# A change to a kernel

A Trainium2 kernel in raw Bass. Each change is traced through the code before it is run; then its result is given, and at the end why.

## The kernel

This version passes the check below. Parts that the changes do not touch are left out, as marked.

~~~python
import concourse.bass as bass
from concourse import mybir
from contextlib import ExitStack
F32 = mybir.dt.float32
BF16 = mybir.dt.bfloat16
ALU = mybir.AluOpType
ACT = mybir.ActivationFunctionType
AX = mybir.AxisListType
P = 128
C = 256
CK = C // P
CH = 512
TT = CH // P
HEADS, KVH, HD = 16, 4, 16
REP = HEADS // KVH
KW = KVH * HD
NE = 8
DI, DS, DTR = 512, 16, 16
# ... lines 19 to 23 left out
class Phase:
# ... lines 25 to 28 left out
    def sb(self, name, shape, dtype=F32):
        return self.ctx.enter_context(self.nc.sbuf_tensor(f"{self.tag}_{name}", shape, dtype))
    def sem(self, name):
        self.sems.append(self.nc.alloc_semaphore(f"{self.tag}_{name}"))
# ... lines 33 to 44 left out
def hold(eng, sem, value, passed):
    eng.wait_ge(sem, value)
    eng.sem_inc(passed, 1)
# ... lines 48 to 51 left out
def make_constants(nc, ident):
    with Phase(nc, "const") as ph:
        made = ph.sem("made")
        with nc.Block() as block:
            @block.gpsimd
            def _(pool):
                nc.gpsimd.memset(ident[:, :], 0.0).then_inc(made, 1)
                pool.wait_ge(made, 1)
                nc.gpsimd.affine_select(out=ident[:, :], in_=ident[:, :], compare_op=ALU.not_equal, fill=1.0,
                                        base=0, pattern=[[-1, P]], channel_multiplier=1).then_inc(made, 1)
                pool.wait_ge(made, 2)
def ffn_in(nc, tag, psum, ident, x, t_out, qp, kp, v_out, w_norm, wqT, wkT, wvT, B, S):
    NC = S // CH
    n_chunks = B * NC
    STORES = 16 * (TT + 3 * (CK + 1))
    with Phase(nc, tag) as ph:
        sb, sem = ph.sb, ph.sem
# ... lines 69 to 93 left out
        with nc.Block() as block:
            @block.sync
            def _(sp):
# ... lines 97 to 101 left out
                def chunk(i, last):
# ... lines 103 to 113 left out
                    for part, done in enumerate((high, mid, low)):
                        sp.wait_ge(done, 2 * (i + 1))
                        for m in range(CK):
                            heads = bass.ds(b * HEADS + m * (P // HD), P // HD)
                            sp.dma_start(qp[heads, part, :, token], q3[:, part, m, :]).then_inc(stored, 16)
# ... lines 119 to 123 left out
            def _(dve):
                def norm(i):
# ... lines 126 to 128 left out
                    hold(dve, stats, 2 * TT * i + TT, dve_passed)
# ... lines 130 to 143 left out
                    for t in range(TT):
                        nc.vector.tensor_scalar(tn[:, t, :], xs[:, t, :], mv[:, t, 0:1], rs[:, 0, t:t + 1],
                                                ALU.subtract, ALU.mult).then_inc(t_ready, 1)
# ... lines 147 to 151 left out
                def split(i):
                    dve.wait_ge(q_ps, i + 1)
                    dve.wait_ge(high, 2 * i + 1)
                    nc.vector.tensor_tensor(qr[:, :, :], psum[:, 2:4, :], q3[:, 0, :, :], ALU.subtract).then_inc(rest, 1)
                    dve.wait_ge(high, 2 * i + 2)
                    nc.vector.tensor_tensor(kr[:, :], psum[0:KW, 4, :], k3[:, 0, :], ALU.subtract).then_inc(rest, 1)
                    dve.wait_ge(stored, STORES * i)
                    dve.wait_ge(mid, 2 * i + 1)
                    nc.vector.tensor_tensor(q3[:, 2, :, :], qr[:, :, :], q3[:, 1, :, :], ALU.subtract).then_inc(low, 1)
                    dve.wait_ge(mid, 2 * i + 2)
                    nc.vector.tensor_tensor(k3[:, 2, :], kr[:, :], k3[:, 1, :], ALU.subtract).then_inc(low, 1)
                norm(0)
                def chunk(i, last):
                    if not last:
                        norm(i + 1)
                    split(i)
                looped(dve, n_chunks, chunk)
            @block.tensor
            def _(pe):
                pe.wait_ge(w_in, 64)
                def chunk(i, last):
                    pe.wait_ge(aT_sb, CK * i)
                    for t in range(TT):
                        pe.wait_ge(a_ready, TT * i + t + 1)
                        for k in range(CK):
                            ins = nc.tensor.transpose(psum[:, k, t * P:(t + 1) * P], an[:, t, k * P:(k + 1) * P],
                                                      ident[:, :])
                    ins.then_inc(aT_ps, 1)
# ... lines 180 to 182 left out
                    for m in range(CK):
                        for k in range(CK):
                            ins = nc.tensor.matmul(psum[:, 2 + m, :], wq[:, k, m * P:(m + 1) * P], aT[:, k, :],
                                                   start=k == 0, stop=k == CK - 1)
                    ins.then_inc(q_ps, 1)
                    for k in range(CK):
                        ins = nc.tensor.matmul(psum[0:KW, 4, :], wk[:, k, :], aT[:, k, :],
                                               start=k == 0, stop=k == CK - 1)
                    ins.then_inc(k_ps, 1)
                    for t in range(TT):
                        for k in range(CK):
                            ins = nc.tensor.matmul(psum[:, 5, t * KW:(t + 1) * KW], aT[:, k, t * P:(t + 1) * P],
                                                   wv[:, k, :], start=k == 0, stop=k == CK - 1)
                    ins.then_inc(v_ps, 1)
                looped(pe, n_chunks, chunk)
            @block.scalar
            def _(act):
# ... lines 200 to 204 left out
                def chunk(i, last):
                    act.wait_ge(aT_ps, i + 1)
                    act.wait_ge(v_ps, i)
                    for k in range(CK):
                        nc.scalar.activation(aT[:, k, :], psum[:, k, :], ACT.Copy, scale=wn[:, k:k + 1]).then_inc(aT_sb, 1)
# ... lines 210 to 213 left out
                    nc.scalar.activation(q3[:, 0, :, :], psum[:, 2:4, :], ACT.Copy).then_inc(high, 1)
                    act.wait_ge(k_ps, i + 1)
                    nc.scalar.activation(k3[:, 0, :], psum[0:KW, 4, :], ACT.Copy).then_inc(high, 1)
                    act.wait_ge(v_ps, i + 1)
                    nc.scalar.activation(vs[:, :, :], psum[:, 5, 0:TT * KW].rearrange("p (t n) -> p t n", n=KW),
                                         ACT.Copy).then_inc(v_ready, 1)
                    act.wait_ge(rest, 2 * i + 1)
                    nc.scalar.activation(q3[:, 1, :, :], qr[:, :, :], ACT.Copy).then_inc(mid, 1)
                    act.wait_ge(rest, 2 * i + 2)
                    nc.scalar.activation(k3[:, 1, :], kr[:, :], ACT.Copy).then_inc(mid, 1)
                root(0)
                looped(act, n_chunks, chunk)
PARTS = 6 * HD
SROWS = PARTS + 3
VW = 32
NEG = -3.0e38
def attention(nc, tag, psum, ident, qp, kp, v_in, ao, B, S):
# ... lines 231 to 237 stand in the diff
    NB = len(blocks)
    pieces = []
    for i in range(NT_Q):
        for c in range(0, i + 1, TT):
            w = min(TT, i + 1 - c) * P
            per = CH // w
            pieces += [(i, c, w, range(h, h + per)) for h in range(0, REP, per)]
    NP = len(pieces)
    PB = 4
    LAG = 2
    E0, PV0 = 1, PB - 1
    def diag(s):
        qb, kb = blocks[s]
# ... lines 251 to 295 stand in the diff
        K = [sb(f"k{p}", [SROWS, S], BF16) for p in range(NBUF)]
        V = [sb(f"v{p}", [P, S // P, VW]) for p in range(NBUF)]
        E = sb("e", [P, PB, REP, CH])
        O = sb("o", [P, CH])
        on = sb("on", [P, TT, REP, HD])
# ... lines 301 to 310 stand in the diff
        sp_passed, pool_passed, pe_passed = sem("sp_passed"), sem("pool_passed"), sem("pe_passed")
        s_ps, e_ready, masked, pv = sem("s_ps"), sem("e_ready"), sem("masked"), sem("pv")
        o_sb, oT_ps, recip, normed, stored = sem("o_sb"), sem("oT_ps"), sem("recip"), sem("normed"), sem("stored")
        BANK_O = 4
        LOADS = 160
        N_MADE = 3 * NBUF + 2
        def phase_steps(eng, step):
            step(0, 0, True)
            with eng.Fori(0, (N - 1) // NBUF) as j:
                for r in range(1, NBUF + 1):
                    step(j * NBUF + r, r % NBUF, False)
        with nc.Block() as block:
            @block.sync
            def _(sp):
                def load(it, par):
                    q, k, v = Q[par], K[par], V[par]
                    row = 0
                    for n in (3, 2, 1):
                        src = qp[bass.ds(it * REP, REP), 0:n, :, :]
                        sp.dma_start(q[row:row + n * HD, :, :], src.rearrange("h p d t -> (p d) h t")).then_inc(loaded[par], 16)
                        for r in range(n):
                            sp.dma_start(k[row + r * HD:row + (r + 1) * HD, :],
                                         kp[bass.ds(it, 1), 3 - n, :, :].rearrange("o d t -> (o d) t")).then_inc(loaded[par], 16)
# ... lines 334 to 343 stand in the diff
                    sp.dma_start(ao[bass.ds(b * S + qb * CH, CH), bass.ds(g * REP * HD, REP * HD)]
                                 .rearrange("(t p) c -> p t c", p=P),
                                 on[:, :, :, :].rearrange("p t h d -> p t (h d)")).then_inc(stored, 16)
# ... lines 347 to 365 stand in the diff
            def _(pool):
                pool.wait_ge(made, N_MADE)
                nc.gpsimd.affine_select(out=mask[:, :], in_=mask[:, :], compare_op=ALU.is_ge, fill=NEG, base=0,
                                        pattern=[[-1, P]], channel_multiplier=1).then_inc(made, 1)
                def step(it, par, first):
                    for s in range(NB):
                        if diag(s) >= 0:
                            off = diag(s) * P
                            hold(pool, e_ready, E0 + 2 * (it * NB + s + 1), pool_passed)
                            part = E[:, s % PB, :, off:off + P]
                            nc.gpsimd.affine_select(out=part, in_=part, compare_op=ALU.is_ge, fill=0.0, base=0,
                                                    pattern=[[0, REP], [1, P]], channel_multiplier=-1).then_inc(masked, 1)
                phase_steps(pool, step)
            @block.tensor
# ... lines 380 to 421 stand in the diff
                    pe.wait_ge(e_ready, E0 + 2 * (it * NB + s + 1))
                    if diag(s) >= 0:
                        n_diag = sum(diag(z) >= 0 for z in range(s + 1))
                        pe.wait_ge(masked, it * NQB * TT + n_diag)
                    if kb == 0:
                        pe.wait_ge(o_sb, it * NQB + qb)
                    for h in range(REP):
                        ins = nc.tensor.matmul(psum[32 * h:32 * h + VW, BANK_O, off:CH], V[par][:, kb, :],
# ... lines 430 to 453 stand in the diff
                            ins = nc.tensor.matmul(psum[:, h, off:CH], k[:, kb * P:(kb + 1) * P],
# ... lines 455 to 502 stand in the diff
                        for hp in range(2):
                            act.wait_ge(s_ps, 2 * (it * NB + s) + hp + 1)
                            if hp == 0:
                                act.wait_ge(pv, PV0 + it * NB + s - PB + 1)
                            nc.scalar.activation(E[:, s % PB, 2 * hp:2 * hp + 2, off:CH], psum[:, 2 * hp:2 * hp + 2, off:CH],
                                                 ACT.Exp, scale=HD ** -0.5).then_inc(e_ready, 1)
                        if s >= LAG and closes(s - LAG):
# ... lines 510 to 519 stand in the diff
                    act.wait_ge(oT_ps, it * NQB + qb)
                    nc.scalar.activation(O[:, :], psum[:, BANK_O, :], ACT.Copy).then_inc(o_sb, 1)
                phase_steps(act, step)
                output(N - 1, NB - 1)
            @block.vector
            def _(dve):
                for p in range(NBUF):
                    nc.vector.memset(V[p][:, :, HD:VW], 0.0).then_inc(made, 1)
                    nc.vector.memset(K[p][PARTS:SROWS, :], 1.0).then_inc(made, 1)
                dve.wait_ge(made, 2 * NBUF)
                for p in range(NBUF):
# ... lines 531 to 558 stand in the diff
                    dve.wait_ge(stored, 16 * (it * NQB + qb))
                    nc.vector.tensor_tensor(on[:, :, :, :], o[:, :, :, 0:HD],
# ... lines 561 to 584 stand in the diff
    ADDED0 = 6
    with Phase(nc, tag) as ph:
        sb, sem = ph.sb, ph.sem
        aos = sb("aos", [P, TT, C])
        ts = sb("ts", [P, TT, C])
        xs = [sb(f"xs{p}", [P, TT, C]) for p in range(2)]
        h = [sb(f"h{p}", [P, TT, C]) for p in range(2)]
        un = sb("un", [P, TT, C])
        aT = sb("aT", [P, CK, CH])
        uT = [sb(f"uT{p}", [P, CK, CH]) for p in range(2)]
# ... lines 595 to 616 left out
        BANK_A, BANK_O, BANK_L, BANKS_E = 0, 2, 2, (4, 5, 6, 7)
# ... lines 618 to 624 left out
        with nc.Block() as block:
            @block.sync
            def _(sp):
                def load(i, par, first=False):
                    if not first:
                        hold(sp, aT_ps, i, sp_passed)
                        hold(sp, h_ready, 2 * i, sp_passed)
                    sp.dma_start(aos[:, :, :], rows(ao, i)).then_inc(at_in, 16)
                    sp.dma_start(ts[:, :, :], rows(t_in, i)).then_inc(at_in, 16)
                    if not first:
# ... lines 635 to 642 left out
                def step(i, par, nxt):
                    if nxt:
# ... lines 645 to 650 left out
            def _(pool):
# ... lines 652 to 657 left out
            def _(pe):
                pe.wait_ge(w_in, 80)
                def project(i):
                    pe.wait_ge(at_in, 32 * (i + 1))
                    pe.wait_ge(uT_sb, CK * i)
                    for t in range(TT):
                        for k in range(CK):
                            ins = nc.tensor.transpose(psum[:, BANK_A + k, t * P:(t + 1) * P],
                                                      aos[:, t, k * P:(k + 1) * P], ident[:, :])
                    ins.then_inc(aT_ps, 1)
                    pe.wait_ge(aT_sb, CK * (i + 1))
                    pe.wait_ge(l_sb, i)
                    for t in range(TT):
                        o = psum[:, BANK_O + t // 2, (t % 2) * C:(t % 2 + 1) * C]
                        for k in range(CK):
                            ins = nc.tensor.matmul(o, aT[:, k, t * P:(t + 1) * P], wo[:, k, :],
                                                   start=k == 0, stop=k == CK - 1)
                        if t % 2:
                            ins.then_inc(o_ps, 1)
                def gate(i, par):
                    for t in range(TT):
                        pe.wait_ge(u_ready, TT * i + t + 1)
                        for k in range(CK):
                            ins = nc.tensor.transpose(psum[:, BANK_A + k, t * P:(t + 1) * P],
                                                      un[:, t, k * P:(k + 1) * P], ident[:, :])
                    ins.then_inc(uT_ps, 1)
                    pe.wait_ge(uT_sb, CK * (i + 1))
                    for t in range(TT):
                        for k in range(CK):
                            ins = nc.tensor.matmul(psum[:, BANK_L, t * NE:(t + 1) * NE], uT[par][:, k, t * P:(t + 1) * P],
                                                   wg[:, k, :], start=k == 0, stop=k == CK - 1)
                    ins.then_inc(l_ps, 1)
                def experts(i, par, tiles):
                    for t in tiles:
                        for e in range(NP):
                            n = t * NP + e
                            pe.wait_ge(added, ADDED0 + TT * NE * i + 2 * (n - 3))
                            for k in range(CK):
                                ins = nc.tensor.matmul(psum[:, BANKS_E[n % 4], :], uT[par][:, k, t * P:(t + 1) * P],
                                                       we[:, k, 2 * e:2 * e + 2, :], start=k == 0, stop=k == CK - 1)
                            ins.then_inc(e_ps, 1)
                project(0)
                gate(0, 0)
                def step(i, par, nxt):
                    if nxt:
                        project(i + 1)
                    experts(i, par, range(0, TT - 1))
                    if nxt:
# ... lines 706 to 709 left out
            def _(act):
                act.wait_ge(w_in, 80)
                def first(i, par):
                    act.wait_ge(aT_ps, i + 1)
                    act.wait_ge(o_ps, 2 * i)
                    for k in range(CK):
                        nc.scalar.activation(aT[:, k, :], psum[:, BANK_A + k, :], ACT.Copy).then_inc(aT_sb, 1)
# ... lines 717 to 726 left out
                    if not (isinstance(i, int) and i < 2):
                        act.wait_ge(e_ps, TT * NP * (i - 1))
                    for k in range(CK):
                        nc.scalar.activation(uT[par][:, k, :], psum[:, BANK_A + k, :], ACT.Copy, scale=wn[:, k:k + 1]).then_inc(uT_sb, 1)
# ... lines 731 to 733 left out
                first(0, 0)
                def step(i, par, nxt):
                    if nxt:
                        first(i + 1, 1 - par)
                phase_steps(act, step)
            @block.vector
            def _(dve):
# ... lines 741 to 743 left out
                def normalise(i, par):
                    for n in range(2):
                        dve.wait_ge(o_ps, 2 * i + n + 1)
                        dve.wait_ge(at_in, 32 * (i + 1))
                        nc.vector.tensor_tensor(h[par][:, 2 * n:2 * n + 2, :],
                                                psum[:, BANK_O + n, :].rearrange("p (t c) -> p t c", t=2),
                                                ts[:, 2 * n:2 * n + 2, :], ALU.add).then_inc(h_ready, 1)
                    dve.wait_ge(squares, TT * (i + 1))
                    nc.vector.tensor_scalar(va[:, :], ss[:, :], 1.0 / C, 1e-6, ALU.mult, ALU.add).then_inc(small, 1)
                    dve.wait_ge(small, i + 1)
                    nc.vector.reciprocal(ri[:, :], va[:, :]).then_inc(inv_var, 1)
                    dve.wait_ge(roots, i + 1)
                    dve.wait_ge(uT_ps, i)
                    for t in range(TT):
                        nc.vector.tensor_scalar(un[:, t, :], h[par][:, t, :], rs[:, t:t + 1], None, ALU.mult).then_inc(u_ready, 1)
                def choose(i, par):
                    done = [0]
                    def did(ins):
                        ins.then_inc(gated, 1)
# ... lines 763 to 770 left out
                    did(nc.vector.reduce_max(best[:, :], lg[:, :, :], AX.X))
                    did(nc.vector.tensor_copy(sel[:, :, :], best[:, :].unsqueeze(2).to_broadcast([P, TT, NE])))
                    did(nc.vector.tensor_tensor(dl[:, :, :], lg[:, :, :], sel[:, :, :], ALU.subtract))
# ... lines 774 to 817 left out
def mamba_in(nc, tag, psum, ident, x, base, xp, zs, w_norm, b_norm, inT, B, S):
    NC = S // CH
    n_chunks = B * NC
    with Phase(nc, tag) as ph:
        sb, sem = ph.sb, ph.sem
# ... lines 823 to 840 left out
        with nc.Block() as block:
            @block.sync
            def _(sp):
# ... lines 844 to 867 left out
            def _(dve):
# ... lines 869 to 907 left out
            def _(pe):
                pe.wait_ge(w_in, 48)
                def chunk(i, last):
                    pe.wait_ge(aT_sb, CK * i)
                    for t in range(TT):
                        pe.wait_ge(a_ready, TT * i + t + 1)
                        for k in range(CK):
                            ins = nc.tensor.transpose(psum[:, k, t * P:(t + 1) * P], an[:, t, k * P:(k + 1) * P],
# ... lines 916 to 918 left out
                    for m in range(DM):
                        for half, bank, read, made in ((0, 2, x_ready, x_ps), (1, 4, z_ready, z_ps)):
                            if not (isinstance(i, int) and i == 0 and m < 2):
                                pe.wait_ge(read, DM * i + m - 1)
                            at = half * DI + m * P
                            for k in range(CK):
                                ins = nc.tensor.matmul(psum[:, bank + m % 2, :], wi[:, k, at:at + P], aT[:, k, :],
# ... lines 926 to 934 left out
            def _(act):
# ... lines 936 to 954 left out
def mamba_scan(nc, tag, psum, ident, reverse, xp, zs, y_other, y_out, conv_w, conv_b, xprojT, dtT, dt_b, a_log, d_w, B, S):
    NC = S // CH
    N = B * NC
    BC = 2 * DS
# ... lines 959 to 961 left out
    BANK_A = 4
# ... lines 963 to 971 left out
        sb, sem = ph.sb, ph.sem
# ... lines 973 to 1021 left out
                def store(i):
                    hold(sp, y_ready, DM * (i + 1), sp_passed)
                    sp.dma_start(cols(y_out, place(i)), yo[:, :, :]).then_inc(stored, 16)
# ... lines 1025 to 1162 left out
                    def split(at):
                        act.wait_ge(xp_ps, i + 1)
                        act.wait_ge(bc_rest, i)
                        nc.scalar.activation(xd[:, :], psum[0:BC + DTR, at, :], ACT.Copy).then_inc(xd_sb, 1)
                        act.wait_ge(xd_sb, i + 1)
                        nc.scalar.activation(bc[par][0:BC, :], xd[0:BC, :], ACT.Copy).then_inc(bc_high, 1)
# ... lines 1169 to 1254 left out
                    def split():
                        dve.wait_ge(bc_high, i + 1)
                        nc.vector.tensor_tensor(rest[:, :], xd[0:BC, :], bc[par][0:BC, :], ALU.subtract).then_inc(bc_rest, 1)
                        dve.wait_ge(bc_rest, i + 1)
                        nc.vector.tensor_copy(mid0[:, :], rest[:, :]).then_inc(made, 1)
# ... lines 1260 to 1326 left out
        sb, sem = ph.sb, ph.sem
# ... lines 1328 to 1331 left out
        w_in, loaded = sem("w_in"), [sem("loaded_even"), sem("loaded_odd")]
# ... lines 1333 to 1378 left out
def macaron_block(nc, x, out, f, m, B, S):
    NT, N = B * S, B * S // CH
# ... lines 1381 to 1391 left out
        psum = ctx.enter_context(nc.psum_tensor("psum", [P, 8, CH], F32))
        ident = ctx.enter_context(nc.sbuf_tensor("ident", [P, P], F32))
# ... lines 1394 to 1400 left out
        for tag, reverse, other, to in (("f", False, None, y), ("r", True, y, yz)):
# ... lines 1402 to 1405 left out
def kernel(**inputs):
# ... lines 1407 to 1410 left out
    B, S, _ = a["L0_attn_x"].shape
    turned = lambda w: np.ascontiguousarray(np.swapaxes(w, -1, -2))
# ... lines 1413 to 1428 left out
    aps = {}
    for part, arrays in (("", data), ("f_", ffn), ("m_", mamba)):
        aps[part] = {k: nc.dram_tensor(f"in_{part}{k}", w.shape, mybir.dt.from_np(w.dtype), kind="ExternalInput").ap()
                     for k, w in arrays.items()}
# ... lines 1433 to 1437 left out
~~~

## The check

Each version is built for the chip and then run in the instruction-level simulator with its race detector on. The run must end, and the outputs must be finite and agree with the reference within bounds. A version can fail by a data race, a semaphore race, a deadlock, NaN or inf, wrong values, a read of memory that it has not written, or a refusal by the build. The simulator fills memory that was never written with NaN and refuses most reads of bytes that still belong to an earlier tile. The race detector takes semaphore waits and drains, with what follows from them, as order. Queue order serves between TensorE's matmuls and transposes, except in the row-tile case below; on another engine it does not order a compute instruction's write after an earlier compute instruction's read, whatever the distance. It also counts as data races, when nothing orders them, two engines on one PSUM bank and 32-partition quadrant, reads included; two matmuls from different row tiles of one tiling mode into one bank and quadrant; and two Pool instructions in which different Q7 cores both read or both write the same 16 partitions, the cores being counted from each operand's start partition. A wait on an engine's compute instruction covers its earlier compute instructions. Most reads of SBUF or PSUM bytes last written under another tensor's name are refused, padding included.

## Change 1, to the kernel above

~~~diff
--- before.py
+++ after.py
@@ -231,7 +231,6 @@
     NT_Q = S // P
     NQB = S // CH
     N = B * KVH
-    MROWS = REP * NT_Q
     NBUF = 3
     assert N > 1 and (N - 1) % NBUF == 0
     blocks = [(qb, kb) for qb in range(NQB) for kb in range(TT * (qb + 1))]
@@ -251,45 +250,71 @@
         return kb - TT * qb
     def closes(s):
         return s >= 0 and blocks[s][1] == TT * (blocks[s][0] + 1) - 1
-    M_END = NB - 5 if NB >= 10 else 1
-    M_TURN = M_END
-    M_MID = M_TURN + 1
-    span = [CH - max(diag(s), 0) * P + 64 for s in range(NB)]
-    cost = [w * len(heads) + 90 for _, _, w, heads in pieces]
-    before = [0]
-    for s in range(NB):
-        due = sum(cost) * sum(span[:s + 1]) / sum(span[:M_END])
-        n = before[-1]
-        while n < NP and sum(cost[:n + 1]) <= due + 1:
-            n += 1
-        before.append(n)
-    assert before[M_END] == NP
-    share = [pieces[before[s]:before[s + 1]] for s in range(NB)]
-    uses = []
-    for s in range(NB):
-        uses += [("piece", n) for n in range(before[s], before[s + 1])]
+    HALF = NT_Q // 2
+    MR = REP * HALF
+    NP0 = sum(i < HALF for i, _, _, _ in pieces)
+    s_half = next(s for s in range(NB) if blocks[s][0] == NQB // 2)
+    D = max(1, s_half - 4)
+    width = [CH - max(diag(s), 0) * P for s in range(NB)]
+    def back_close(s):
         back = s - LAG - 1
         if back >= 0 and closes(back):
-            uses += [("out", blocks[back][0])]
-        elif back < 0 and closes(NB + back):
-            uses += [("out", NQB - 1)]
-        uses += [("max", 0)] * (s == M_TURN)
-    uses += [("gap", 0)] * (-len(uses) % 3)
-    place = {use: n for n, use in enumerate(uses)}
-    turn_bank = lambda use: 5 + place[use] % 3
+            return blocks[back][0]
+        if back < 0 and closes(NB + back):
+            return NQB - 1
+        return None
+    def spread(todo, steps, beside):
+        work = [w * len(heads) + 64 for _, _, w, heads in (pieces[n] for n in todo)]
+        room = [7 * width[s] + 400 for s in steps]
+        total, got, cum, out = sum(work) + sum(beside[s] for s in steps), 0, 0, []
+        used = 0
+        for k, s in enumerate(steps):
+            used += beside[s]
+            due = total * sum(room[:k + 1]) / sum(room)
+            n = got
+            while n < len(todo) and used + work[n] <= due + 1:
+                used += work[n]
+                n += 1
+            if s == steps[-1]:
+                n = len(todo)
+            out.append(todo[got:n])
+            got = n
+        return out
+    beside = [900 * (back_close(s) is not None) for s in range(NB)]
+    steps = list(range(NB))
+    turned = [0]
+    for s in steps:
+        turned.append(turned[-1] + 7 * width[s] + 400)
+    T = NP - NP * turned[D] // turned[NB]
+    assert NP0 < T < NP
+    head = spread(list(range(T)), steps[D:], beside)
+    tails = {False: spread(list(range(T, NP)), steps[:D], beside), True: spread(list(range(NP0, NP)), steps[:D], beside)}
+    F0 = D + next(k for k, todo in enumerate(head) if NP0 - 1 in todo)
+    TURN1, TURN0 = D, max(F0, D) + 1
+    assert TURN0 + 1 < NB
+    def share(first, s):
+        return [("tail", n) for n in tails[first][s]] if s < D else [("head", n) for n in head[s - D]]
+    U = {}
+    for first in (False, True):
+        uses = []
+        for s in range(NB):
+            uses += share(first, s)
+            qb = back_close(s)
+            if qb is not None and not (first and s <= LAG):
+                uses += [("out", qb)]
+            uses += [("max", 1)] * (s == TURN1) + [("max", 0)] * (s == TURN0)
+        U[first] = [("gap", 0)] * (-len(uses) % 3) + uses
+    place = {first: {use: n for n, use in enumerate(U[first])} for first in U}
+    turn_bank = lambda first, use: 5 + place[first][use] % 3
     def out_of(it, qb):
         return it - 1 if qb == NQB - 1 else it
-    def used_before(it, use):
-        n = place[use] - 3
-        for _ in range(len(uses)):
-            at, kind = (it, uses[n]) if n >= 0 else (it - 1, uses[n + len(uses)])
-            early = isinstance(it, int) and ((kind[0] == "out" and out_of(at, kind[1]) < 0) or at < -1 or (at == -1 and kind[0] == "out"))
-            if kind[0] != "gap" and not early:
-                return at, kind
-            n -= 3
-            if n < -len(uses):
-                return None
-        return None
+    def used_before(first, it, use):
+        n = place[first][use] - 3
+        if n >= 0 and U[first][n][0] != "gap":
+            return it, U[first][n]
+        if first:
+            return None
+        return it - 1, U[False][-3:][place[first][use] % 3]
     with Phase(nc, tag) as ph:
         sb, sem = ph.sb, ph.sem
         Q = [sb(f"q{p}", [SROWS, REP, S], BF16) for p in range(NBUF)]
@@ -301,10 +326,10 @@
         rec = sb("rec", [P, TT, REP])
         mask = sb("mask", [P, P], BF16)
         identb = sb("identb", [P, P], BF16)
-        mx = sb("mx", [P, REP, NT_Q, NQB])
-        nm = sb("nm", [P, MROWS])
-        m3 = sb("m3", [MROWS, 3, P], BF16)
-        mr = sb("mr", [MROWS, P])
+        mx = sb("mx", [P, REP, 2, HALF, NQB])
+        nm = sb("nm", [P, REP, HALF])
+        m3 = sb("m3", [MR, 3, P], BF16)
+        mr = sb("mr", [MR, P])
         made, loaded = sem("made"), [sem(f"loaded{p}") for p in range(NBUF)]
         m_ps, m_red, n_max, mT_ps = sem("m_ps"), sem("m_red"), sem("n_max"), sem("mT_ps")
         m_high, m_rest, m_mid, m_low, m_in = sem("m_high"), sem("m_rest"), sem("m_mid"), sem("m_low"), sem("m_in")
@@ -334,10 +359,11 @@
                         row += n * HD
                     sp.dma_start(v[:, :, 0:HD], v_in[bass.ds(it, 1), :, :].rearrange("o (n p) d -> p (o n) d", p=P)
                                  ).then_inc(loaded[par], 16)
-                def put_maxima(it, par):
+                def put_maxima(it, par, g):
                     for p_ in range(3):
-                        sp.wait_ge((m_high, m_mid, m_low)[p_], it + 1)
-                        sp.dma_start(Q[par][PARTS + p_:PARTS + p_ + 1, :, :], m3[:, p_, :]).then_inc(m_in, 16)
+                        sp.wait_ge((m_high, m_mid, m_low)[p_], 2 * it + g + 1)
+                        sp.dma_start(Q[par][PARTS + p_:PARTS + p_ + 1, :, g * HALF * P:(g + 1) * HALF * P], m3[:, p_, :]
+                                     ).then_inc(m_in, 16)
                 def store(it, qb):
                     b, g = it // KVH, it % KVH
                     sp.wait_ge(normed, it * NQB + qb + 1)
@@ -347,19 +373,24 @@
                 sp.wait_ge(made, N_MADE + 1)
                 for it in range(NBUF - 1):
                     load(it, it)
-                put_maxima(0, 0)
+                put_maxima(0, 0, 0)
                 def step(it, par, first):
                     if not first:
                         store(it - 1, NQB - 1)
                         hold(sp, pv, PV0 + it * NB, sp_passed)
                     load((it + 2) % N, (par + 2) % NBUF)
-                    for qb in range(NQB - 1):
-                        store(it, qb)
-                    put_maxima(it + 1, (par + 1) % NBUF)
+                    for s in range(NB):
+                        if s == TURN1 + 1:
+                            put_maxima(it, par, 1)
+                        if s == TURN0 + 1:
+                            put_maxima(it + 1, (par + 1) % NBUF, 0)
+                        qb = back_close(s)
+                        if qb is not None and qb < NQB - 1:
+                            store(it, qb)
                 phase_steps(sp, step)
                 store(N - 1, NQB - 1)
                 sp.wait_ge(stored, 16 * NQB * N)
-                sp.wait_ge(m_in, 48 * (N + 1))
+                sp.wait_ge(m_in, 48 * (2 * N + 1))
                 for p in range(NBUF):
                     sp.wait_ge(loaded[p], LOADS * len(range(p, N + 2, NBUF)))
             @block.gpsimd
@@ -380,42 +411,41 @@
             def _(pe):
                 pe.sem_inc(pv, PV0)
                 pe.wait_ge(made, N_MADE + 1)
-                def bank_is_free(it, use):
-                    found = used_before(it, use)
+                def bank_is_free(first, it, use):
+                    found = used_before(first, it, use)
                     if found is None:
                         return
                     at, (kind, n) = found
-                    if kind == "piece":
+                    if kind == "tail":
+                        pe.wait_ge(m_red, at * NP + n + 1)
+                    elif kind == "head":
                         pe.wait_ge(m_red, (at + 1) * NP + n + 1)
                     elif kind == "out":
                         pe.wait_ge(normed, out_of(at, n) * NQB + n + 1)
                     elif kind == "max":
-                        pe.wait_ge(m_high, at + 2)
-                        pe.wait_ge(m_rest, at + 2)
-                def maxima(it, par, first, todo, beside=True):
+                        pe.wait_ge(m_high, 2 * (at + 1 - n) + n + 1)
+                        pe.wait_ge(m_rest, 2 * (at + 1 - n) + n + 1)
+                def maximum(par, n, turn):
                     q, k = Q[par], K[par]
-                    if first == 0 and todo:
-                        pe.wait_ge(loaded[par], LOADS * (it // NBUF + 1))
-                    for n, (i, c, w, heads) in enumerate(todo, first):
-                        turn = turn_bank(("piece", n))
-                        if beside:
-                            bank_is_free(it - 1, ("piece", n))
-                        else:
-                            same = [j for j in range(n) if turn_bank(("piece", j)) == turn]
-                            if same:
-                                pe.wait_ge(m_red, same[-1] + 1)
-                        for j, h in enumerate(heads):
-                            at = psum[:, turn, j * w:(j + 1) * w]
-                            is_diag = c + TT > i
-                            ins = nc.tensor.matmul(at, q[0:PARTS, h, i * P:(i + 1) * P], k[0:PARTS, c * P:c * P + w],
-                                                   start=True, stop=not is_diag)
-                            if is_diag:
-                                ins = nc.tensor.matmul(psum[:, turn, (j + 1) * w - P:(j + 1) * w], identb[:, :], mask[:, :],
-                                                       start=False, stop=True)
-                        ins.then_inc(m_ps, 1)
-                def turn_maxima(it):
-                    hold(pe, n_max, it + 1, pe_passed)
-                    nc.tensor.transpose(psum[0:MROWS, turn_bank(("max", 0)), 0:P], nm[:, :], ident[:, :]).then_inc(mT_ps, 1)
+                    i, c, w, heads = pieces[n]
+                    for j, h in enumerate(heads):
+                        at = psum[:, turn, j * w:(j + 1) * w]
+                        is_diag = c + TT > i
+                        ins = nc.tensor.matmul(at, q[0:PARTS, h, i * P:(i + 1) * P], k[0:PARTS, c * P:c * P + w],
+                                               start=True, stop=not is_diag)
+                        if is_diag:
+                            ins = nc.tensor.matmul(psum[:, turn, (j + 1) * w - P:(j + 1) * w], identb[:, :], mask[:, :],
+                                                   start=False, stop=True)
+                    ins.then_inc(m_ps, 1)
+                def maxima(first, it, par, todo):
+                    for kind, n in todo:
+                        if (kind, n) == ("head", 0):
+                            pe.wait_ge(loaded[(par + 1) % NBUF], LOADS * ((it + 1) // NBUF + 1))
+                        bank_is_free(first, it, (kind, n))
+                        maximum(par if kind == "tail" else (par + 1) % NBUF, n, turn_bank(first, (kind, n)))
+                def turn_maxima(it, g, turn):
+                    hold(pe, n_max, 2 * it + g + 1, pe_passed)
+                    nc.tensor.transpose(psum[0:MR, turn, 0:P], nm[:, :, :].rearrange("p h i -> p (h i)"), ident[:, :]).then_inc(mT_ps, 1)
                 def weighted(it, par, s):
                     qb, kb = blocks[s]
                     off = max(diag(s), 0) * P
@@ -430,24 +460,29 @@
                                                E[:, s % PB, h, off:CH], start=kb == 0, stop=closes(s),
                                                tile_position=(0, 32 * h))
                     ins.then_inc(pv, 1)
-                def turn_output(it, qb, at):
+                def turn_output(it, qb, turn):
                     pe.wait_ge(o_sb, it * NQB + qb + 1)
-                    if at is not None:
-                        bank_is_free(at, ("out", qb))
-                    for t in range(TT):
-                        ins = nc.tensor.transpose(psum[:, turn_bank(("out", qb)), t * P:(t + 1) * P], O[:, t * P:(t + 1) * P], ident[:, :])
+                    for t in range(TT):
+                        ins = nc.tensor.transpose(psum[:, turn, t * P:(t + 1) * P], O[:, t * P:(t + 1) * P], ident[:, :])
                     ins.then_inc(oT_ps, 1)
-                for s in range(NB):
-                    maxima(0, 0, before[s], share[s], beside=False)
-                turn_maxima(0)
+                pe.wait_ge(loaded[0], LOADS)
+                for n in range(NP0):
+                    if n >= 3:
+                        pe.wait_ge(m_red, n - 2)
+                    maximum(0, n, 5 + n % 3)
+                turn_maxima(0, 0, 5)
+                pe.wait_ge(m_high, 1)
+                pe.wait_ge(m_rest, 1)
                 def step(it, par, first):
                     q, k = Q[par], K[par]
-                    nxt = (par + 1) % NBUF
                     last = (par + 2) % NBUF
-                    pe.wait_ge(m_in, 48 * (it + 1))
                     for s in range(NB):
                         qb, kb = blocks[s]
                         off = max(diag(s), 0) * P
+                        if s == 0:
+                            pe.wait_ge(m_in, 48 * (2 * it + 1))
+                        if s == s_half:
+                            pe.wait_ge(m_in, 48 * (2 * it + 2))
                         def score(h):
                             if h % 2 == 0:
                                 pe.wait_ge(e_ready, E0 + 2 * (it * NB + s) + h // 2 - 1)
@@ -455,48 +490,51 @@
                                                    q[:, h, qb * CH + off:(qb + 1) * CH], start=True, stop=True)
                             if h % 2:
                                 ins.then_inc(s_ps, 1)
-                        cut = [before[s] + len(share[s]) * n // 4 for n in range(5)]
+                        todo = share(first, s)
+                        cut = [len(todo) * n // 4 for n in range(5)]
                         def some_maxima(n):
-                            maxima(it + 1, nxt, cut[n], pieces[cut[n]:cut[n + 1]])
+                            maxima(first, it, par, todo[cut[n]:cut[n + 1]])
                         score(0)
                         score(1)
                         some_maxima(0)
                         score(2)
+                        some_maxima(1)
                         score(3)
-                        some_maxima(1)
                         some_maxima(2)
                         if s >= LAG:
                             weighted(it, par, s - LAG)
                         elif not first:
                             weighted(it - 1, last, NB + s - LAG)
                         some_maxima(3)
-                        back = s - LAG - 1
-                        if back >= 0 and closes(back):
-                            turn_output(it, blocks[back][0], it)
-                        elif back < 0 and closes(NB + back) and not first:
-                            turn_output(it - 1, NQB - 1, it)
-                        if s == M_TURN:
-                            bank_is_free(it, ("max", 0))
-                            turn_maxima(it + 1)
+                        out = back_close(s)
+                        if out is not None and not (first and s <= LAG):
+                            bank_is_free(first, it, ("out", out))
+                            turn_output(out_of(it, out), out, turn_bank(first, ("out", out)))
+                        if s == TURN1:
+                            bank_is_free(first, it, ("max", 1))
+                            turn_maxima(it, 1, turn_bank(first, ("max", 1)))
+                        if s == TURN0:
+                            bank_is_free(first, it, ("max", 0))
+                            turn_maxima(it + 1, 0, turn_bank(first, ("max", 0)))
                 phase_steps(pe, step)
                 for s in range(NB - LAG, NB):
                     weighted(N - 1, (N - 1) % NBUF, s)
-                pe.wait_ge(m_red, (N + 1) * NP)
-                pe.wait_ge(m_rest, N + 1)
+                pe.wait_ge(m_red, N * NP + T)
+                pe.wait_ge(m_rest, 2 * N + 1)
                 pe.wait_ge(normed, N * NQB - 1)
-                turn_output(N - 1, NQB - 1, None)
+                turn_output(N - 1, NQB - 1, 5)
             @block.scalar
             def _(act):
-                def split_high(it):
-                    act.wait_ge(mT_ps, it + 1)
-                    act.wait_ge(m_in, 48 * it)
-                    nc.scalar.activation(m3[:, 0, :], psum[0:MROWS, turn_bank(("max", 0)), 0:P], ACT.Copy).then_inc(m_high, 1)
-                def split_middle(it):
-                    act.wait_ge(m_rest, it + 1)
+                def split_high(it, g, turn):
+                    act.wait_ge(mT_ps, 2 * it + g + 1)
+                    act.wait_ge(m_in, 48 * (2 * it + g))
+                    nc.scalar.activation(m3[:, 0, :], psum[0:MR, turn, 0:P], ACT.Copy).then_inc(m_high, 1)
+                def split_middle(it, g):
+                    act.wait_ge(m_rest, 2 * it + g + 1)
                     nc.scalar.activation(m3[:, 1, :], mr[:, :], ACT.Copy).then_inc(m_mid, 1)
                 act.sem_inc(e_ready, E0)
-                split_high(0)
-                split_middle(0)
+                split_high(0, 0, 5)
+                split_middle(0, 0)
                 def step(it, par, first):
                     for s in range(NB):
                         off = max(diag(s), 0) * P
@@ -510,10 +548,14 @@
                             output(it, s - LAG)
                         elif s < LAG and closes(NB + s - LAG) and not first:
                             output(it - 1, NB + s - LAG)
-                        if s == M_TURN:
-                            split_high(it + 1)
-                        if s == M_MID:
-                            split_middle(it + 1)
+                        if s == TURN1:
+                            split_high(it, 1, turn_bank(first, ("max", 1)))
+                        if s == TURN1 + 1:
+                            split_middle(it, 1)
+                        if s == TURN0:
+                            split_high(it + 1, 0, turn_bank(first, ("max", 0)))
+                        if s == TURN0 + 1:
+                            split_middle(it + 1, 0)
                 def output(it, s):
                     qb = blocks[s][0]
                     act.wait_ge(pv, PV0 + it * NB + s + 1)
@@ -531,28 +573,29 @@
                     nc.vector.memset(V[p][:, :, HD:HD + 1], 1.0).then_inc(made, 1)
                 nc.vector.memset(mask[:, :], 0.0).then_inc(made, 1)
                 nc.vector.tensor_copy(identb[:, :], ident[:, :]).then_inc(made, 1)
-                nc.vector.memset(mx[:, :, :, :], NEG).then_inc(recip, 1)
-                def reduce(it, first, todo):
-                    for n, (i, c, w, heads) in enumerate(todo, first):
-                        dve.wait_ge(m_ps, it * NP + n + 1)
-                        if n == 0:
-                            dve.wait_ge(n_max, it)
-                        nc.vector.reduce_max(mx[:, heads[0]:heads[-1] + 1, i, c // TT],
-                                             psum[:, turn_bank(("piece", n)), 0:len(heads) * w].rearrange("p (h w) -> p h w", w=w),
-                                             AX.X).then_inc(m_red, 1)
-                def negate(it):
-                    dve.wait_ge(m_red, (it + 1) * NP)
-                    dve.wait_ge(mT_ps, it)
-                    nc.vector.tensor_reduce(nm[:, :], mx[:, :, :, :].rearrange("p h i c -> p (h i) c"), AX.X, ALU.max,
-                                            negate=True).then_inc(n_max, 1)
-                def split(it):
-                    dve.wait_ge(m_high, it + 1)
-                    nc.vector.tensor_tensor(mr[:, :], psum[0:MROWS, turn_bank(("max", 0)), 0:P], m3[:, 0, :], ALU.subtract).then_inc(m_rest, 1)
-                    dve.wait_ge(m_mid, it + 1)
+                nc.vector.memset(mx[:, :, :, :, :], NEG).then_inc(recip, 1)
+                def reduce(it, n, turn):
+                    i, c, w, heads = pieces[n]
+                    dve.wait_ge(m_ps, it * NP + n + 1)
+                    if n == 0 and not (isinstance(it, int) and it == 0):
+                        dve.wait_ge(n_max, 2 * it - 1)
+                    if n == NP0:
+                        dve.wait_ge(n_max, 2 * it)
+                    nc.vector.reduce_max(mx[:, heads[0]:heads[-1] + 1, i // HALF, i % HALF, c // TT],
+                                         psum[:, turn, 0:len(heads) * w].rearrange("p (h w) -> p h w", w=w),
+                                         AX.X).then_inc(m_red, 1)
+                def negate(it, g):
+                    dve.wait_ge(m_red, it * NP + (NP if g else NP0))
+                    dve.wait_ge(mT_ps, 2 * it + g)
+                    nc.vector.tensor_reduce(nm[:, :, :], mx[:, :, g, :, :], AX.X, ALU.max, negate=True).then_inc(n_max, 1)
+                def split(it, g, turn):
+                    dve.wait_ge(m_high, 2 * it + g + 1)
+                    nc.vector.tensor_tensor(mr[:, :], psum[0:MR, turn, 0:P], m3[:, 0, :], ALU.subtract).then_inc(m_rest, 1)
+                    dve.wait_ge(m_mid, 2 * it + g + 1)
                     nc.vector.tensor_tensor(m3[:, 2, :], mr[:, :], m3[:, 1, :], ALU.subtract).then_inc(m_low, 1)
-                def normalise(it, qb):
+                def normalise(it, qb, turn):
                     dve.wait_ge(oT_ps, it * NQB + qb + 1)
-                    o = psum[:, turn_bank(("out", qb)), :].rearrange("p (t h d) -> p t h d", t=TT, h=REP)
+                    o = psum[:, turn, :].rearrange("p (t h d) -> p t h d", t=TT, h=REP)
                     dve.wait_ge(normed, it * NQB + qb)
                     nc.vector.reciprocal(rec[:, :, :], o[:, :, :, HD]).then_inc(recip, 1)
                     dve.wait_ge(recip, it * NQB + qb + 2)
@@ -561,24 +604,27 @@
                                             rec[:, :, :].unsqueeze(3).to_broadcast([P, TT, REP, HD]), ALU.mult
                                             ).then_inc(normed, 1)
                 dve.wait_ge(recip, 1)
-                for s in range(NB):
-                    reduce(0, before[s], share[s])
-                negate(0)
-                split(0)
+                for n in range(NP0):
+                    reduce(0, n, 5 + n % 3)
+                negate(0, 0)
+                split(0, 0, 5)
                 def step(it, par, first):
                     for s in range(NB):
-                        reduce(it + 1, before[s], share[s])
-                        back = s - LAG - 1
-                        if back >= 0 and closes(back):
-                            normalise(it, blocks[back][0])
-                        elif back < 0 and closes(NB + back) and not first:
-                            normalise(it - 1, NQB - 1)
-                        if s == M_END - 1:
-                            negate(it + 1)
-                        if s == M_MID:
-                            split(it + 1)
+                        for kind, n in share(first, s):
+                            reduce(it if kind == "tail" else it + 1, n, turn_bank(first, (kind, n)))
+                        out = back_close(s)
+                        if out is not None and not (first and s <= LAG):
+                            normalise(out_of(it, out), out, turn_bank(first, ("out", out)))
+                        if s == D - 1:
+                            negate(it, 1)
+                        if s == F0:
+                            negate(it + 1, 0)
+                        if s == TURN1 + 1:
+                            split(it, 1, turn_bank(first, ("max", 1)))
+                        if s == TURN0 + 1:
+                            split(it + 1, 0, turn_bank(first, ("max", 0)))
                 phase_steps(dve, step)
-                normalise(N - 1, NQB - 1)
+                normalise(N - 1, NQB - 1, 5)
 def ffn_out(nc, tag, psum, ident, ao, t_in, x, x_out, w_norm, woT, gateT, expT, n_chunks):
     NP = NE // 2
     GATE = 13
~~~

### Trace

1. Hunks in order.
- Planning: `M_TURN`, `M_MID` and `before` go. `HALF`, `MR`, `NP0`, `D`, `spread`, `T`, `F0`, `TURN1`, `TURN0`, `U` and `used_before(first, it, use)` come. They set the rotation over banks 5, 6 and 7.
- Buffers: `mx`, `nm`, `m3` and `mr` are halved or split by group g.
- SP: `put_maxima(it, par, g)` writes half of the columns, and stores and puts interleave by s. `m_in` now counts 48 per half.
- PE: `maximum`, `maxima`, `turn_maxima(it, g, turn)` and `bank_is_free` with tail, head, out and max kinds. A prologue handles `NP0` pieces, and a second `m_in` wait stands at `s_half`.
- ACT: `split_high` and `split_middle` run twice per step.
- DVE: `reduce`, `negate(it, g)`, `split(it, g, turn)` and `normalise(it, qb, turn)` run in a new order.

2. Layout of the halves. `nm` is viewed as `(h i)`, so row h*HALF+i of the transpose holds tile i of head h. The destination `Q[par][..., :, g * HALF * P:(g + 1) * HALF * P]` runs h, then i, then token, so the element orders agree. Both sides have REP*HALF*P elements. `tensor_reduce` takes `mx[:, :, g, :, :]` of [P, REP, HALF, NQB] and gives [P, REP, HALF], which is the shape of `nm`. The entries no piece writes stay NEG from the memset, and `recip` >= 1 orders it.

3. Piece counts. The prologue does pieces 0 to NP0-1 of item 0. Step 0 does tails NP0 to NP-1 of item 0 and heads 0 to T-1 of item 1. Later steps do tails T to NP-1, then heads. `m_ps` and `m_red` for piece n of item it stay at it*NP+n+1, and the final wait `N * NP + T` matches.

4. Could the halves of `mx` or `nm` be overwritten early? Piece 0 of item 1 waits `n_max` >= 1, which is negate(0, 0). `negate(it, g)` waits `mT_ps` >= 2*it+g, the transpose that read the last `nm`. `m3` is rewritten only after `m_in` >= 48*(2*it+g). These orders close.

5. Could Q be loaded over while tails still read it? In step it SP waits `pv` >= PV0+it*NB before loading buffer (par+2)%3, which item it-1 used. The tails of it-1 precede the last of those weighted matmuls on PE, whose matmuls complete in order according to the Trainium skill's TensorE page. Closed.

6. Next the rotation around `("max", 1)`. S is not printed, so S=2048 is tried first: NT_Q=16, NQB=4, NB=40. Pieces per i within a group of four are 1, 2, 4, 4 plus 4 for each full chunk, so NP=11+27+43+59=140 and NP0=38. `s_half`=12, D=8. The weight 7*width+400 is 3984, 3088, 2192 or 1296; the total is 137856 and `turned[8]`=26496. T=140-26=114, so the assertion holds.

7. `spread` for the heads: 114 pieces cost 576 each, save twelve at 448, 64128 in all. Steps 14 and 26 add 1800, so the total is 65928 over a room of 111360. At s=8 due is 2358: pieces 0 to 3 cost 576+576+576+448=2176, and a fifth would make 2624. At s=9 due is 4186: pieces 4, 5, 6 and 7 bring it to 4096. So `head[0]` is [0..3] and `head[1]` is [4..7].

8. `U` for s=8 and s=9 is therefore head 0, 1, 2, 3, max 1, head 4, 5, 6, 7. `back_close(8)` looks at s=5, which does not close, so nothing comes between. Head 6 stands exactly three places after max 1, in the same bank. `used_before` returns `(it, ("max", 1))` for it, in the first step too, since n is well above 0.

9. What does PE wait for before head 6? `bank_is_free` gives `pe.wait_ge(m_high, 2 * (at + 1 - n) + n + 1)` and the same for `m_rest`. With at=0 and n=1 both are 2. `m_high` reaches 2 in ACT's `split_high(0, 1, ...)` at s=8, which needs the transpose and `m_in` >= 48. `m_rest` reaches 2 only in DVE's `split(0, 1, ...)`.

10. Where does DVE run that split? `if s == TURN1 + 1: split(it, 1, ...)` is at s=9, after `for kind, n in share(first, s): reduce(...)`. That loop reduces heads 4, 5, 6 and 7 first. `reduce` for head 6 of item 1 begins with `dve.wait_ge(m_ps, it * NP + n + 1)` = 147, which PE raises only when it issues head 6. PE's cuts at s=9 are 0, 1, 2, 3, 4, so head 6 falls in `some_maxima(2)`, behind the wait for `m_rest`. PE waits for DVE and DVE waits for PE. No other instruction raises either semaphore.

11. Does the cycle depend on S? For S=1024: NB=12, NP=38, D=1, T=34. At s=2 only head 3 (and `out` later) follows max 1, so that place is safe. Piece 10 falls at s=5, so `F0`=5 and `TURN0`=6. The due at s=7 grows by about 2450, four pieces of 576 or so. The third of them waits for `m_rest` >= 2*it+3 from `split(it + 1, 0, ...)`, which DVE reaches only after reducing all of s=7. The same cycle closes one turn later.

12. Did the old code have this cycle? It put `M_TURN = M_END`, with every piece before it, and the maximum's followers were few. The new code puts heads directly after the turn, at about four per step, so the distance of three banks falls inside one DVE step.

13. Is anything met sooner? In the prologue, `maximum(0, n, 5 + n % 3)` waits `m_red` >= n-2, and the transpose into bank 5 follows `n_max` >= 1, which follows all reductions. PE then waits `m_high` and `m_rest` for the bank before step 0. Tails in step 0 use three free banks, then wait on `m_red`. ACT at s=8 gets `mT_ps` >= 2, since DVE negates at s=7. SP's put at s=9 needs `m_low`, which also comes from the blocked split. Nothing here races before the stall.

14. Weighing: layouts, counts and buffer reuse close. The cycle between PE's `m_rest` wait and DVE's `m_ps` wait lies in fixed program order on both engines, so it holds on every schedule. It should be met in the first step of attention. The forecast is a deadlock.

Verdict before the run: it deadlocks (chance of passing: 3 in 100).

### Result

The version was refused by the build.

~~~text
ValueError: Unable to balance aps with more than 3 dims for APs ffn1_att_q0 and ffn1_att_m3 with shapes [1, 4, 8, 128] and [32, 1, 1, 128]; aps [[8192, 1], [2048, 4], [128, 8], [1, 128]] and [[384, 32], [1, 1], [1, 1], [1, 128]]
  line 1442, in ffn: attention(nc, f"{tag}_att", psum, ident, qp, kp, v, ao, B, S)
  line 348, in attention: @block.sync
  line 376, in _: put_maxima(0, 0, 0)
  line 365, in put_maxima: sp.dma_start(Q[par][PARTS + p_:PARTS + p_ + 1, :, g * HALF * P:(g + 1) * HALF * P], m3[:, p_, :]
~~~

## Trying a fix

The build refuses `put_maxima(0, 0, 0)`. Its destination in `ffn1_att_q0` is one row, four heads 2048 apart, eight tiles 128 apart and 128 tokens; `ffn1_att_m3` gives 32 rows 384 apart. Formerly all S columns were taken, so heads and tiles joined into one run of 64. The new slice `g * HALF * P:(g + 1) * HALF * P` leaves gaps between heads: four dimensions, where three are allowed. One transfer per head supplies [1, 8, 128], keeps Q's layout, and makes each half's `m_in` total 48 * REP; every `m_in` wait must follow. Steps 6 to 10 hold as well: head 6 waits for `m_rest`, which DVE raises after reducing head 6. `m_rest` must therefore come at the end of the turn's own step, with the low part left one step later.

~~~diff
--- before.py
+++ after.py
@@ -363,6 +363,7 @@
                     for p_ in range(3):
                         sp.wait_ge((m_high, m_mid, m_low)[p_], 2 * it + g + 1)
-                        sp.dma_start(Q[par][PARTS + p_:PARTS + p_ + 1, :, g * HALF * P:(g + 1) * HALF * P], m3[:, p_, :]
-                                     ).then_inc(m_in, 16)
+                        for h in range(REP):
+                            sp.dma_start(Q[par][PARTS + p_:PARTS + p_ + 1, h, g * HALF * P:(g + 1) * HALF * P],
+                                         m3[h * HALF:(h + 1) * HALF, p_, :]).then_inc(m_in, 16)
                 def store(it, qb):
                     b, g = it // KVH, it % KVH
@@ -391,5 +392,5 @@
                 store(N - 1, NQB - 1)
                 sp.wait_ge(stored, 16 * NQB * N)
-                sp.wait_ge(m_in, 48 * (2 * N + 1))
+                sp.wait_ge(m_in, 48 * REP * (2 * N + 1))
                 for p in range(NBUF):
                     sp.wait_ge(loaded[p], LOADS * len(range(p, N + 2, NBUF)))
@@ -481,7 +482,7 @@
                         off = max(diag(s), 0) * P
                         if s == 0:
-                            pe.wait_ge(m_in, 48 * (2 * it + 1))
+                            pe.wait_ge(m_in, 48 * REP * (2 * it + 1))
                         if s == s_half:
-                            pe.wait_ge(m_in, 48 * (2 * it + 2))
+                            pe.wait_ge(m_in, 48 * REP * (2 * it + 2))
                         def score(h):
                             if h % 2 == 0:
@@ -528,5 +529,5 @@
                 def split_high(it, g, turn):
                     act.wait_ge(mT_ps, 2 * it + g + 1)
-                    act.wait_ge(m_in, 48 * (2 * it + g))
+                    act.wait_ge(m_in, 48 * REP * (2 * it + g))
                     nc.scalar.activation(m3[:, 0, :], psum[0:MR, turn, 0:P], ACT.Copy).then_inc(m_high, 1)
                 def split_middle(it, g):
@@ -589,7 +590,8 @@
                     dve.wait_ge(mT_ps, 2 * it + g)
                     nc.vector.tensor_reduce(nm[:, :, :], mx[:, :, g, :, :], AX.X, ALU.max, negate=True).then_inc(n_max, 1)
-                def split(it, g, turn):
+                def split_rest(it, g, turn):
                     dve.wait_ge(m_high, 2 * it + g + 1)
                     nc.vector.tensor_tensor(mr[:, :], psum[0:MR, turn, 0:P], m3[:, 0, :], ALU.subtract).then_inc(m_rest, 1)
+                def split_low(it, g):
                     dve.wait_ge(m_mid, 2 * it + g + 1)
                     nc.vector.tensor_tensor(m3[:, 2, :], mr[:, :], m3[:, 1, :], ALU.subtract).then_inc(m_low, 1)
@@ -608,5 +610,6 @@
                     reduce(0, n, 5 + n % 3)
                 negate(0, 0)
-                split(0, 0, 5)
+                split_rest(0, 0, 5)
+                split_low(0, 0)
                 def step(it, par, first):
                     for s in range(NB):
@@ -620,8 +623,12 @@
                         if s == F0:
                             negate(it + 1, 0)
+                        if s == TURN1:
+                            split_rest(it, 1, turn_bank(first, ("max", 1)))
                         if s == TURN1 + 1:
-                            split(it, 1, turn_bank(first, ("max", 1)))
+                            split_low(it, 1)
+                        if s == TURN0:
+                            split_rest(it + 1, 0, turn_bank(first, ("max", 0)))
                         if s == TURN0 + 1:
-                            split(it + 1, 0, turn_bank(first, ("max", 0)))
+                            split_low(it + 1, 0)
                 phase_steps(dve, step)
                 normalise(N - 1, NQB - 1, 5)
~~~

Each head's transfer balances to three dimensions, and twelve increments of 16 match all changed waits. DVE now raises `m_rest` after the turn's transpose and ACT's copy, before PE needs the bank at the next step. If `TURN0` equals `TURN1 + 1`, the low part still precedes the next rest, and that rest waits `m_high`, whose `split_high` waits `m_in` for the puts behind `m_low`, so `mr` is safe. The risks are a further refusal over dimensions, an unseen order fault in the new rotation, or larger `m_in` counts. Passing looks more likely than not. Chance of passing: 77 in 100.

The patched version passed the check.

The pass confirms that one transfer per head builds and that the new `m_in` totals fit; the version was not run on a chip. The patch cures the refusal. It gives up one transfer per part: four stand in its place. No run tested the DVE hunk alone, so its need rests on steps 6 to 10. "`m_rest` must therefore come at the end of the turn's own step" is too strong: the start of DVE's next step, before the `reduce` loop, would also serve.

## Why change 1 failed

The rule comes from the message: the builder balances two access patterns only if, after merging and splitting to a common shape, at most three dimensions remain. The message's destination has more than three only with its leading dimension of size 1, the single row, so that one counts too. Before the change the destination was `Q[par][PARTS + p_:PARTS + p_ + 1, :, :]`, one contiguous run that merged across heads. The second rule, by the trace: an engine may not wait for an increment that another engine gives only after work the first has still to issue.

On a chip. The build refuses this version, so no program exists and nothing reaches a chip.

The trace in hindsight. Step 2 fell short. Its element orders and counts are right, but it quoted this destination and stopped there, without counting the dimensions of the DMA. Step 13 asked whether anything is met sooner but considered only run-time events, not the build. Step 14 was wrong that the layouts close, so its forecast named a deadlock where the build refuses the kernel first.

The deadlock of steps 8 to 10 recounts correctly for S=2048: T=114, heads 0 to 3 at s=8, heads 4 to 7 at s=9, PE waiting `m_rest` >= 2 and DVE waiting `m_ps` >= 147. No run showed it, since the build stopped first. The patched version does not have it: `split_rest` stands at the end of DVE's step `TURN1` or `TURN0`, before the next step's reductions, and `split_low` comes one step later. Step 11's case S=1024 is not the S of the refused call.

To carry over. When a DMA that wrote a whole row is narrowed to a slice of each sub-row, write out both access patterns, merge what is contiguous, split them to a common shape and count the dimensions, with the leading one of size 1 included where it is, as here in `ffn1_att_q0`, the single row of an SBUF tensor; equal element order and count do not show that the builder can balance them.
